# A change to a kernel

A Trainium2 kernel in raw Bass. Each change is traced through the code before it is run; then its result is given, and at the end why.

## The inputs

From the reference program:

~~~python
kernel_name = 'mk_conv_preact_d1_conv_nchw64_r2_933e22'
~~~

The reference program's inputs, by name, type and shape:

~~~text
x: float32 [4, 32, 128, 128]
L0_conv_qw: float32 [32, 32, 3, 3]
L0_conv_qb: float32 [32]
L0_conv_kw: float32 [32, 32, 3, 3]
L0_conv_kb: float32 [32]
L0_conv_vw: float32 [32, 32, 3, 3]
L0_conv_vb: float32 [32]
L0_conv_gq: float32 [128]
L0_conv_bq: float32 [128]
L0_conv_gk: float32 [128]
L0_conv_bk: float32 [128]
L0_conv_gv: float32 [128]
L0_conv_bv: float32 [128]
L0_conv_bias_table: float32 [225, 8]
L0_conv_proj_w: float32 [128, 128]
L0_conv_proj_b: float32 [128]
L0_conv_c1w: float32 [32, 32, 3, 3]
L0_conv_c1b: float32 [32]
L0_conv_c2w: float32 [32, 32, 3, 3]
L0_conv_c2b: float32 [32]
~~~

## The kernel

This version passes the check below. Parts that the changes do not touch are left out, as marked.

~~~python
from contextlib import ExitStack
import numpy as np
import concourse.bass as bass
from concourse import mybir
F32 = mybir.dt.float32
F16 = mybir.dt.float16
BF16 = mybir.dt.bfloat16
ALU = mybir.AluOpType
ACT = mybir.ActivationFunctionType
AX = mybir.AxisListType
RMAX = bass.bass_isa.ReduceOp.max
P = 128
B, C, IMG = 4, 32, 128
WIN = 16
TS = WIN // 2
TOK = TS * TS
E = 4 * C
HEADS = 8
HD = E // HEADS
HP = HEADS // 2
NROW = IMG // WIN
NWIN = IMG // WIN
PAIRS = NROW * NWIN // 2
G = IMG // 2
NT = G * G
HALO = TS + 1
QKV = 3 * E
VW = 2 * HD + 1
GN_EPS = 1e-5
LN_EPS = 1e-5
SCALE = (C // HEADS) ** -0.5
XN_UP = 64.0
W_TOP = 16.0
QK_TOP = 8192.0
LN_BOUND = float(E) ** 0.5
GQ, BQ, GK, BK, EVEN, ODD, GV, BV, PB, C1B, C2B = range(11)
NVEC = 11
T1R = 5
T1N = (G + 1) // T1R
T2R = 8
T2N = G // T2R
def conv_attention(nc, x_al, x_sh, mask, wqkv, bqkv, bias_t, proj_t, vecs, w1, w2, ident, sel_mean, sel_ones, tok_ident, out):
    with ExitStack() as ctx:
        def sb(name, shape, dt=F32):
            return ctx.enter_context(nc.sbuf_tensor(name, shape, dt))
        def psum(name, shape, dt=F32):
            return ctx.enter_context(nc.psum_tensor(name, shape, dt))
        def sem(name):
            return ctx.enter_context(nc.semaphore(name))
        y_ps = [psum(f"y_ps{i}", [P, 512]) for i in range(2)]
        t_ps = psum("t_ps", [P, 2, 2, P])
        s_ps = psum("s_ps", [P, 2, 512])
        pt_ps = psum("pt_ps", [P, HP, P])
        o_ps = psum("o_ps", [P, HP, 2, VW])
        ox_ps = psum("ox_ps", [P, 512])
        vec = sb("vec", [P, NVEC])
        idf = sb("idf", [P, P])
        selm = sb("selm", [P, P])
# ... lines 59 to 71 left out
        w1s = sb("w1s", [P, 4, P])
        w2s = sb("w2s", [P, 4, P])
# ... lines 74 to 80 left out
        s_inv = sb("s_inv", [P, 1])
# ... lines 82 to 84 left out
        xst = sb("xst", [P, NT])
        gst = sb("gst", [P, 8, 6])
        gmv = sb("gmv", [P, 2])
        gm = sb("gm", [P, 8])
        maskr = sb("maskr", [P, HALO * HALO])
        xr = sb("xr", [P, G + 2, G + 2])
        hgrid = sb("hgrid", [P, G + 1, G + 1])
        xf = [sb(f"xf{i}", [P, 512]) for i in range(2)]
        yt = [sb(f"yt{i}", [P, 512]) for i in range(2)]
        xs = [sb(f"xs{i}", [P, NWIN, HALO * HALO]) for i in range(2)]
        xnf = [sb(f"xnf{i}", [P, NWIN, HALO * HALO]) for i in range(2)]
        x_hi = [sb(f"x_hi{i}", [P, 4, NWIN * TOK], F16) for i in range(2)]
        x_lo = [sb(f"x_lo{i}", [P, 4, NWIN * TOK], F16) for i in range(2)]
# ... lines 98 to 122 left out
        loaded_xst = sem("loaded_xst")
        loaded_xs = [sem(f"loaded_xs{i}") for i in range(2)]
        gn_chain = sem("gn_chain")
        gn_pe = sem("gn_pe")
        gn_dve = sem("gn_dve")
        gn_pool = sem("gn_pool")
        image_scaled = sem("image_scaled")
        xr_begun = sem("xr_begun")
        xn_done = sem("xn_done")
        xhi_done = sem("xhi_done")
        xlo_done = sem("xlo_done")
        conv_done = sem("conv_done")
# ... lines 135 to 139 left out
        ln_v = sem("ln_v")
# ... lines 141 to 145 left out
        biased = sem("biased")
# ... lines 147 to 157 left out
        xr_added = sem("xr_added")
        c1_done = sem("c1_done")
        gelu_done = sem("gelu_done")
        h_border = sem("h_border")
        c2_done = sem("c2_done")
        xf_loaded = [sem(f"xf_loaded{i}") for i in range(2)]
        res_added = sem("res_added")
        ln_pow = sem("ln_pow")
        h_rows = sem("h_rows")
        scores_bank = sem("scores_bank")
        y_ready = sem("y_ready")
        stored = [sem(f"stored{i}") for i in range(2)]
        NCONST = 13
        BODY, BODIES = 8, 2
        PROLOGUE = range(-4, BODY)
        EPILOGUE = range(BODY * (1 + BODIES), PAIRS + 4)
        head_pair = [hp for bank in range(2) for hp in range(bank, HP, 2)]
        c_ps = [y_ps[0][:, :], y_ps[1][:, :], s_ps[:, 0, :], s_ps[:, 1, :]]
        def steps(e, b, step):
            for i in PROLOGUE:
                step(i, b * PAIRS, b * (PAIRS // 2), b * NROW, b * (NROW // 2), 0)
            with e.Fori(0, BODIES) as t:
                for i in range(BODY, 2 * BODY):
                    step(i, b * PAIRS + t * BODY, b * (PAIRS // 2) + t * (BODY // 2), b * NROW + t * (BODY // 4),
                         b * (NROW // 2) + t * (BODY // 8), t * (BODY // 4))
            for i in EPILOGUE:
                step(i, b * PAIRS, b * (PAIRS // 2), b * NROW, b * (NROW // 2), 0)
        def at_offset(t, a):
            return t[:, a, :].rearrange("p (w i j) -> p w i j", w=NWIN, i=TS)
        def shifted_groups(t, a):
            g = t[:, :, :].rearrange("p w (i j) -> p w i j", i=HALO)
            return g[:, :, a // 2:a // 2 + TS, a % 2:a % 2 + TS]
        parts_of = ((0,), (1,), (2, 3), ())
        def has(n):
            return 0 <= n < PAIRS
        block = ctx.enter_context(nc.Block())
        @block.sync
        def _(sp):
            for dst, src in ((vec, vecs), (idf, ident), (selm, sel_mean), (ones_f, sel_ones), (tokid, tok_ident),
                             (maskt, mask), (wst, wqkv), (bst, bqkv), (biasS, bias_t), (projw, proj_t),
                             (w1s, w1), (w2s, w2)):
                full = tuple(slice(None) for _ in dst.shape)
                sp.dma_start(dst[full], src).then_inc(loaded_consts, 16)
            with sp.Fori(0, B) as b:
                sp.wait_ge(xr_begun, b + 1)
                sp.dma_start(xst[:, :], x_al[b]).then_inc(loaded_xst, 16)
                for r in range(NROW):
                    if r >= 2:
                        sp.wait_ge(xn_done, b * NROW + r)
                    else:
                        sp.wait_ge(xn_done, b * NROW + 1)
                    sp.dma_start(xs[r % 2][:, :, :], x_sh[b, :, r, :].rearrange("p (w t) -> p w t", w=NWIN)).then_inc(
                        loaded_xs[r % 2], 16)
                for t in range(T2N):
                    if t >= 2:
                        sp.wait_ge(y_ready, b * T2N + (t - 1) + 1)
                    else:
                        sp.wait_ge(y_ready, b * T2N + 1)
                    sp.dma_start(xf[t % 2][:, :], x_al[b, :, 512 * t:512 * (t + 1)]).then_inc(xf_loaded[t % 2], 16)
                    if t >= 1:
                        sp.wait_ge(y_ready, b * T2N + t + 1)
                        sp.dma_start(out[b, :, 512 * (t - 1):512 * t], yt[(t - 1) % 2][:, :]).then_inc(
                            stored[(t - 1) % 2], 16)
                sp.wait_ge(y_ready, b * T2N + T2N + 1)
                sp.dma_start(out[b, :, 512 * (T2N - 1):], yt[(T2N - 1) % 2][:, :]).then_inc(stored[(T2N - 1) % 2], 16)
            for i in range(2):
                sp.wait_ge(stored[i], 16 * B * T2N // 2 + 16)
        @block.vector
        def _(v):
            n = [0]
            def link(ins):
                n[0] += 1
                ins.then_inc(setup_dve, 1)
                v.wait_ge(setup_dve, n[0])
            v.memset(neg_half[:, :], -0.5).then_inc(xr_begun, 1)
            v.memset(wait_slot[:, :], 0.0).then_inc(xn_done, 1)
            v.memset(s_inv[:, :], 0.0).then_inc(res_added, 1)
            v.memset(pbias[:, :], 0.0).then_inc(y_ready, 1)
            v.memset(maskr[:, :], 0.0).then_inc(stored[0], 16)
            v.memset(gm[:, :], 0.0).then_inc(stored[1], 16)
            v.memset(xr[:, :, :], 0.0)
            for t in v_bd:
                v.memset(t[:, :, :, :], 0.0)
# ... lines 241 to 278 left out
            for j in range(3):
                link(v.tensor_copy(b_tmp[:, :], bst[:, :]))
                link(v.tensor_copy(b_parts[32 * j:32 * j + 32, :], b_tmp[32 * j:32 * j + 32, :]))
                link(v.tensor_tensor(bst[:, :], bst[:, :], b_tmp[:, :], ALU.subtract))
            link(v.tensor_scalar(projg[:, :], projw[:, :], vec[:, GV:GV + 1], None, ALU.mult))
            v.wait_ge(setup_pe, 1)
            link(v.tensor_tensor(pbias[:, :], ox_ps[:, 0:1], vec[:, PB:PB + 1], ALU.add))
            v.tensor_copy(amax[:, 0:1], amax_all[:, 0:1]).then_inc(weights_ready, 1)
            with v.Fori(0, B) as b:
                v.wait_ge(loaded_xst, 16 * b + 16)
                for j in range(8):
                    ins = v.bn_stats(gst[:, j, :], xst[:, 512 * j:512 * (j + 1)])
                ins.then_inc(gn_chain, 1)
                v.wait_ge(gn_chain, b * 7 + 1)
                v.tensor_copy(wait_slot[:, :], vec[:, 0:1])
                v.bn_aggr(gmv[:, :], gst[:, :, :]).then_inc(gn_dve, 1)
                v.wait_ge(gn_pe, b * 2 + 1)
                v.tensor_copy(gm[:, 0:1], ox_ps[:, 0:1]).then_inc(gn_chain, 1)
                v.wait_ge(gn_chain, b * 7 + 2)
                v.tensor_tensor(gm[:, 1:2], gmv[:, 0:1], gm[:, 0:1], ALU.subtract).then_inc(gn_chain, 1)
                v.wait_ge(gn_chain, b * 7 + 3)
                v.scalar_tensor_tensor(gm[:, 2:3], gm[:, 1:2], gm[:, 1:2], gmv[:, 1:2], ALU.mult, ALU.add).then_inc(
                    gn_dve, 1)
                v.wait_ge(gn_pe, b * 2 + 2)
                v.tensor_scalar(gm[:, 3:4], ox_ps[:, 0:1], GN_EPS, None, ALU.add).then_inc(gn_dve, 1)
                v.wait_ge(gn_pool, b + 1)
                v.tensor_scalar(maskr[:, :], maskt[:, :], gm[:, 4:5], XN_UP, ALU.mult, ALU.mult).then_inc(gn_chain, 1)
                v.tensor_tensor(gm[:, 5:6], gm[:, 0:1], gm[:, 4:5], ALU.mult).then_inc(gn_chain, 1)
                v.wait_ge(gn_chain, b * 7 + 5)
                v.tensor_tensor(gm[:, 6:7], pbias[:, :], gm[:, 5:6], ALU.subtract).then_inc(gn_chain, 1)
                v.wait_ge(gn_chain, b * 7 + 6)
                v.tensor_scalar(xr[:, 1:G + 1, 1:G + 1], xst[:, :].rearrange("p (i j) -> p i j", i=G),
                                gm[:, 4:5], gm[:, 6:7], ALU.mult, ALU.add).then_inc(xr_begun, 1)
                v.tensor_copy(gm[:, 7:8], gm[:, 6:7]).then_inc(gn_chain, 1)
                def row(r, r0, rr0):
                    v.wait_ge(loaded_xs[r % 2], (rr0 + (r // 2 + 1)) * 16)
                    if r >= 2:
                        v.wait_ge(xlo_done, (r0 + (r - 1)) * 4)
                    v.scalar_tensor_tensor(
                        xnf[r % 2][:, :, :], xs[r % 2][:, :, :], gm[:, 0:1],
                        maskr[:, :].unsqueeze(1).to_broadcast([P, NWIN, HALO * HALO]),
                        ALU.subtract, ALU.mult).then_inc(xn_done, 1)
                def step(i, p0, h0, r0, rr0, row0):
                    if i % 4 == 0 and 2 <= (i + 8) // 4 < NROW:
                        row((i + 8) // 4, r0, rr0)
                    if i % 2 == 1 and has(i + 1):
                        h = (i + 1) // 2
# ... lines 326 to 338 left out
                        v.tensor_tensor(k_lo[h % 2][:, :], qk_t[h % 2][:, 1, :], k_hi[h % 2][:, :],
                                        ALU.subtract).then_inc(qk_split, 1)
                    if has(i + 4):
                        m = i + 4
                        v.wait_ge(conv_done, p0 + (m + 1))
                        if m >= 2:
                            v.wait_ge(ln_scales, p0 + (m - 1))
# ... lines 346 to 348 left out
                        v.wait_ge(ln_stats, p0 + (m + 1))
                        v.tensor_copy(wait_slot[:, :], vec[:, 0:1])
                        for t in range(3):
                            ins = v.bn_aggr(ln_mv[m % 2][:, t, :], ln_st[m % 2][:, t, :])
                        ins.then_inc(ln_moments, 1)
                    if i % 4 == 3 and i >= 7:
                        r = (i - 7) // 4
                        v.wait_ge(proj_done, r0 + (r + 1))
                        rows = xr[:, bass.ds((row0 + r) * TS + 1, TS), 1:G + 1].rearrange("p i (w j) -> p w i j", w=NWIN)
                        v.tensor_tensor(rows, rows, ox_ps[:, :].rearrange("p (w i j) -> p w i j", w=NWIN, i=TS),
                                        ALU.add).then_inc(xr_added, 1)
                    if has(i):
                        v.wait_ge(scores_done, p0 + (i + 1))
                        if i >= 4:
                            v.wait_ge(ptr_done, p0 + (i - 3))
                        v.scalar_tensor_tensor(sc[i % 4][:, :, :, :].rearrange("p (a h) w k -> p a (h w k)", a=2),
                                               s_ps[:, :, 0:256], s_inv[:, 0:1], biasS[:, :, :],
                                               ALU.mult, ALU.add).then_inc(biased, 1)
                        v.wait_ge(biased, p0 + (i + 1))
                        if i >= 2:
                            v.wait_ge(shifted, p0 + (i - 1))
                        v.tensor_reduce(mx[i % 2][:, :, :], sc[i % 4][:, :, :, :], AX.X, ALU.max).then_inc(maxed, 1)
                    if has(i - 2):
# ... lines 372 to 377 left out
                        for par in range(2):
                            q = slice(64 * par, 64 * par + 64)
                            ins = v.tensor_tensor(
                                on[m % 2][q, :, par, :, :],
                                o_ps[q, :, :, HD * par:HD * (par + 1)].rearrange("p h w d -> p w h d"),
                                rs[m % 2][q, :, :].rearrange("p h w -> p w h").unsqueeze(3).to_broadcast(
                                    [64, 2, HP, HD]),
                                ALU.mult)
                        ins.then_inc(normed, 1)
                row(0, b * NROW, b * (NROW // 2))
                row(1, b * NROW, b * (NROW // 2))
                steps(v, b, step)
                v.wait_ge(gelu_done, b * T1N + T1N)
                v.memset(hgrid[64:128, 0:1, :], 0.0)
                v.memset(hgrid[0:64, G:G + 1, :], 0.0).then_inc(h_rows, 1)
                v.wait_ge(h_rows, b + 1)
                for q in range(4):
                    out_of = 0 if q % 2 else G
                    ins = v.memset(hgrid[32 * q:32 * q + 32, :, out_of:out_of + 1], 0.0)
                ins.then_inc(h_border, 1)
                for t in range(T2N):
                    v.wait_ge(c2_done, b * T2N + (t + 1))
                    v.wait_ge(stored[t % 2], (b * (T2N // 2) + t // 2 + 1) * 16)
                    v.scalar_tensor_tensor(yt[t % 2][:, :].rearrange("p (i j) -> p i j", i=T2R),
                                           c_ps[t % 4].rearrange("p (i j) -> p i j", i=T2R), vec[:, C2B:C2B + 1],
                                           xr[:, 1 + T2R * t:1 + T2R * (t + 1), 1:G + 1],
                                           ALU.add, ALU.add).then_inc(res_added, 1)
                    v.wait_ge(res_added, b * T2N + (t + 1) + 1)
                    v.wait_ge(xf_loaded[t % 2], (b * (T2N // 2) + (t // 2 + 1)) * 16)
                    v.tensor_tensor(yt[t % 2][:, :], yt[t % 2][:, :], xf[t % 2][:, :], ALU.add).then_inc(y_ready, 1)
        @block.gpsimd
        def _(pool):
            pool.wait_ge(setup_dve, 2)
            pool.partition_all_reduce(amax_all[:, 0:7], amax[:, 0:7], P, RMAX).then_inc(setup_pool, 1)
            pool.wait_ge(weights_ready, 2)
            with pool.Fori(0, B) as b:
                pool.wait_ge(gn_dve, b * 3 + 3)
                pool.tensor_tensor(gm[:, 4:5], gm[:, 3:4], neg_half[:, 0:1], ALU.pow).then_inc(gn_pool, 1)
                def part(r, a, p0, r0):
                    pool.wait_ge(xhi_done, (r0 + r) * 4 + a + 1)
                    if r >= 2:
                        pool.wait_ge(conv_done, p0 + (4 * r - 4))
                    pool.tensor_tensor(at_offset(x_lo[r % 2], a), shifted_groups(xnf[r % 2], a),
                                       at_offset(x_hi[r % 2], a), ALU.subtract).then_inc(xlo_done, 1)
                def step(i, p0, h0, r0, rr0, row0):
                    if has(i + 4):
                        m = i + 4
                        j = m % 2
                        pool.wait_ge(ln_moments, p0 + (m + 1))
                        if m >= 2:
                            pool.wait_ge(ln_v, p0 + (m - 1))
                        pool.tensor_tensor(ln_ve[j][:, :], ln_mv[j][:, :, 1], eps_y[:, :], ALU.add)
                        pool.tensor_scalar(ln_nm[j][:, :], ln_mv[j][:, :, 0], -1.0, None, ALU.mult).then_inc(
                            ln_var_eps, 1)
                        pool.wait_ge(ln_var_eps, p0 + (m + 1))
                        pool.tensor_tensor(ln_rs[j][:, :], ln_ve[j][:, :], neg_half[:, 0:3], ALU.pow).then_inc(
                            ln_pow, 1)
                        pool.wait_ge(ln_pow, p0 + (m + 1))
                        pool.tensor_tensor(ln_nr[j][:, :], ln_nm[j][:, :], ln_rs[j][:, :], ALU.mult).then_inc(
                            ln_scales, 1)
                    if has(i):
                        pool.wait_ge(maxed, p0 + (i + 1))
                        pool.tensor_tensor(sc[i % 4][:, :, :, :], sc[i % 4][:, :, :, :],
                                           mx[i % 2][:, :, :].unsqueeze(3).to_broadcast([P, HP, 2, TOK]),
                                           ALU.subtract).then_inc(shifted, 1)
                    if 2 <= (i + 8) // 4 < NROW:
                        for a in parts_of[i % 4]:
                            part((i + 8) // 4, a, p0, r0)
                for r in range(2):
                    for a in range(4):
                        part(r, a, b * PAIRS, b * NROW)
                steps(pool, b, step)
        @block.scalar
        def _(act):
            act.wait_ge(weights_ready, 2)
            with act.Fori(0, B) as b:
                def part(r, a, p0, r0):
                    act.wait_ge(xn_done, r0 + (r + 1) + 1)
                    if r >= 2:
                        act.wait_ge(conv_done, p0 + (4 * r - 4))
                    act.activation(at_offset(x_hi[r % 2], a), shifted_groups(xnf[r % 2], a), ACT.Copy).then_inc(
                        xhi_done, 1)
                def step(i, p0, h0, r0, rr0, row0):
                    if 2 <= (i + 8) // 4 < NROW:
                        for a in parts_of[i % 4]:
                            part((i + 8) // 4, a, p0, r0)
                    if i % 2 == 0 and has(i + 2):
                        h = (i + 2) // 2
                        act.wait_ge(tr_done, p0 + (2 * h + 2))
                        if h >= 2:
                            act.wait_ge(qk_split, h0 + (h - 1))
                        for t in range(2):
                            ins = act.activation(qk_t[h % 2][:, t, :], t_ps[:, t, :, :].rearrange("p a n -> p (a n)"),
                                                 ACT.Identity, scale=qk_aff[:, 2 * t:2 * t + 1],
                                                 bias=qk_aff[:, 2 * t + 1:2 * t + 2])
                        ins.then_inc(qkt_done, 1)
                    if has(i - 1):
                        m = i - 1
                        act.wait_ge(ptr_done, p0 + (m + 1))
                        if m >= 2:
                            act.wait_ge(pv_done, p0 + (m - 1))
                        act.activation(pt[m % 2][:, :, :], pt_ps[:, :, :], ACT.Copy).then_inc(pt_copied, 1)
                    if i % 4 == 2 and i >= 6:
                        r = (i - 6) // 4
                        act.wait_ge(ot_done, p0 + (4 * r + 4))
                        if r >= 2:
                            act.wait_ge(proj_done, r0 + (r - 1))
                        act.activation(ot[r % 2][:, :], ox_ps[:, :], ACT.Copy).then_inc(ot_copied, 1)
                    if has(i + 4):
                        m = i + 4
                        j = m % 2
                        act.wait_ge(ln_scales, p0 + (m + 1))
                        if m >= 2:
                            act.wait_ge(tr_done, p0 + (m - 1))
                        for t in range(2):
                            ins = act.activation(qk_n[j][:, t, :], y_ps[j][:, E * t:E * (t + 1)], ACT.Identity,
                                                 scale=ln_rs[j][:, t:t + 1], bias=ln_nr[j][:, t:t + 1])
                        ins.then_inc(ln_qk, 1)
                        if m >= 8:
                            act.wait_ge(pv_done, p0 + (m - 7))
                        for w in range(2):
                            q = slice(64 * w, 64 * w + 64)
                            ins = act.activation(
                                v_bd[m % 8][q, :, w, 0:2 * HD],
                                y_ps[j][q, 2 * E:3 * E].rearrange("p (h d) -> p h d", h=HP), ACT.Identity,
                                scale=ln_rs[j][q, 2:3], bias=ln_nr[j][q, 2:3])
                        ins.then_inc(ln_v, 1)
                    if has(i):
                        act.wait_ge(shifted, p0 + (i + 1))
                        act.activation(sc[i % 4][:, :, :, :], sc[i % 4][:, :, :, :], ACT.Exp).then_inc(exped, 1)
                for r in range(2):
                    for a in range(4):
                        part(r, a, b * PAIRS, b * NROW)
                steps(act, b, step)
                for t in range(T1N):
                    act.wait_ge(c1_done, b * T1N + (t + 1))
                    act.activation(hgrid[:, T1R * t:T1R * (t + 1), :],
                                   c_ps[t % 4][:, 0:T1R * (G + 1)].rearrange("p (i j) -> p i j", i=T1R), ACT.Gelu,
                                   bias=vec[:, C1B:C1B + 1]).then_inc(gelu_done, 1)
        @block.tensor
        def _(pe):
            pe.wait_ge(loaded_consts, 16 * 12)
            pe.matmul(ox_ps[:, 0:1], projw[:, :], vec[:, BV:BV + 1], start=True, stop=True).then_inc(setup_pe, 1)
            pe.wait_ge(weights_ready, 2)
            with pe.Fori(0, B) as b:
                pe.wait_ge(gn_dve, b * 3 + 1)
                pe.matmul(ox_ps[:, 0:1], selm[:, :], gmv[:, 0:1], start=True, stop=True).then_inc(gn_pe, 1)
                pe.wait_ge(gn_dve, b * 3 + 2)
                pe.matmul(ox_ps[:, 0:1], selm[:, :], gm[:, 2:3], start=True, stop=True).then_inc(gn_pe, 1)
                def step(i, p0, h0, r0, rr0, row0):
                    if i % 4 == 3 and i >= 7:
                        r = (i - 7) // 4
                        pe.wait_ge(ot_copied, r0 + (r + 1))
                        pe.matmul(ox_ps[:, :], projg[:, :], ot[r % 2][:, :], start=True, stop=True).then_inc(
                            proj_done, 1)
                    if has(i + 4):
                        m = i + 4
                        r, s = m // 4, m % 4
                        if s == 0:
                            pe.wait_ge(xlo_done, (r0 + (r + 1)) * 4)
                        if m >= 2:
                            pe.wait_ge(ln_v, p0 + (m - 1))
                        else:
                            pe.wait_ge(res_added, b * T2N + 1)
                        y = y_ps[m % 2][:, 0:QKV]
                        pe.matmul(y, ones_b[0:96, :], b_parts[0:96, :], start=True, stop=False)
                        for a in range(4):
                            for xx, ww in ((x_hi, w_hi), (x_hi, w_lo), (x_lo, w_hi)):
                                ins = pe.matmul(y, xx[r % 2][:, a, P * s:P * (s + 1)], ww[:, a, :],
                                                start=False, stop=(a == 3 and xx is x_lo))
                        ins.then_inc(conv_done, 1)
                    if has(i + 3):
                        m = i + 3
                        pe.wait_ge(ln_qk, p0 + (m + 1))
                        if m % 2 == 0 and m >= 2:
                            pe.wait_ge(qkt_done, h0 + m // 2)
                        for t in range(2):
                            ins = pe.transpose(t_ps[:, t, m % 2, :], qk_n[m % 2][:, t, :], idf[:, :])
                        ins.then_inc(tr_done, 1)
                    if has(i):
                        h = i // 2
                        pe.wait_ge(qk_split, h0 + (h + 1))
                        if i >= 1:
                            pe.wait_ge(biased, p0 + i)
                        for hp in range(HP):
                            rows = slice(32 * hp, 32 * hp + 32)
                            if hp >= 2:
                                pe.wait_ge(scores_bank, (p0 + i) * 2 + (hp - 1))
# ... lines 566 to 593 left out
                    if has(i - 3):
                        m = i - 3
                        pe.wait_ge(normed, p0 + (m + 1))
                        if m % 4 == 0 and m >= 4:
                            pe.wait_ge(xr_added, r0 + m // 4)
                        for w in range(2):
                            c0 = P * (m % 4) + TOK * w
                            ins = pe.matmul(ox_ps[:, c0:c0 + TOK], on[m % 2][:, w, :, :, :].rearrange(
                                "p a h d -> p (a h d)"), tokid[:, :], start=True, stop=True)
                        ins.then_inc(ot_done, 1)
                steps(pe, b, step)
                pe.wait_ge(xr_added, b * NROW + NROW)
                pe.wait_ge(ln_v, b * PAIRS + PAIRS)
                pe.wait_ge(biased, b * PAIRS + PAIRS)
                for t in range(T1N):
                    if t >= 4:
                        pe.wait_ge(gelu_done, b * T1N + (t - 3))
                    for a in range(4):
                        ay, ax = a // 2, a % 2
                        ins = pe.matmul(c_ps[t % 4][:, 0:T1R * (G + 1)], w1s[:, a, :],
                                        xr[:, T1R * t + ay:T1R * (t + 1) + ay, ax:ax + G + 1],
                                        start=(a == 0), stop=(a == 3))
                    ins.then_inc(c1_done, 1)
                pe.wait_ge(h_border, b + 1)
                for t in range(T2N):
                    if t >= 4:
                        pe.wait_ge(res_added, b * T2N + (t - 3) + 1)
                    for a in range(4):
                        ay, ax = a // 2, a % 2
                        ins = pe.matmul(c_ps[t % 4], w2s[:, a, :],
                                        hgrid[:, T2R * t + ay:T2R * (t + 1) + ay, ax:ax + G],
                                        start=(a == 0), stop=(a == 3))
                    ins.then_inc(c2_done, 1)
def _phases(n):
    p = np.arange(P)
    return p // (2 * C), p // C % 2, p % C
def _group_weights(w, e_out, shift):
    py, px, ci = _phases(P)
    oy, ox, co = e_out
    wp = np.zeros((P, 4, len(co)), w.dtype)
    for a in range(4):
        ky = (2 * (a // 2) + shift[0] * py[:, None] + shift[1] * oy[None, :] + shift[2]) + 0 * co[None, :]
        kx = (2 * (a % 2) + shift[0] * px[:, None] + shift[1] * ox[None, :] + shift[2]) + 0 * co[None, :]
        ok = (ky >= 0) & (ky < 3) & (kx >= 0) & (kx < 3)
        k, m = np.nonzero(ok)
        wp[k, a, m] = w[co[m], ci[k], ky[k, m], kx[k, m]]
    return wp
def kernel(**inputs):
    import concourse.bacc as _bacc
    from concourse.bass_utils import run_bass_kernel_spmd as _run
    arrays, outputs = _lay_out(inputs)
    nc = _bacc.Bacc("TRN2", target_bir_lowering=False, num_devices=1)
    args = {n: nc.dram_tensor(f"in_{n}_dram", a.shape, mybir.dt.from_np(a.dtype), kind="ExternalInput").ap()
            for n, a in arrays.items()}
    out = nc.dram_tensor("out_0_dram", (B, P, NT), F32, kind="ExternalOutput").ap()
    conv_attention(nc, out=out, **args)
    r = _run(nc, [{f"in_{n}_dram": a for n, a in arrays.items()}], core_ids=[0])
    y = r.results[0]["out_0_dram"].reshape(B, 2, 2, C, G, G)
    return np.ascontiguousarray(y.transpose(0, 3, 4, 1, 5, 2)).reshape(B, C, IMG, IMG)
def _lay_out(inputs):
# ... lines 654 to 656 left out
    x_al = np.ascontiguousarray(xp).reshape(B, P, NT)
    win = xp.reshape(B, 2, 2, C, NROW, TS, NWIN, TS)
    x_sh = np.zeros((B, 2, 2, C, NROW, NWIN, HALO, HALO), x.dtype)
    mask = np.zeros((2, 2, C, HALO, HALO), np.float32)
    for py in range(2):
# ... lines 662 to 664 left out
    x_sh = x_sh.reshape(B, P, NROW, NWIN * HALO * HALO)
# ... lines 666 to 694 left out
    tok_ident = np.tile(np.eye(TOK, dtype=np.float32), (2, 1))
# ... lines 696 to 699 left out
~~~

## The check

Each version is built for the chip and then run in the instruction-level simulator with its race detector on. The run must end, and the outputs must be finite and agree with the reference within bounds. A version can fail by a data race, a semaphore race, a deadlock, NaN or inf, wrong values, a read of memory that it has not written, or a refusal by the build. The simulator fills memory that was never written with NaN and refuses most reads of bytes that still belong to an earlier tile. The race detector takes semaphore waits and drains, with what follows from them, as order. Queue order serves between TensorE's matmuls and transposes, except in the row-tile case below; on another engine it does not order a compute instruction's write after an earlier compute instruction's read, whatever the distance. It also counts as data races, when nothing orders them, two engines on one PSUM bank and 32-partition quadrant, reads included; two matmuls from different row tiles of one tiling mode into one bank and quadrant; and two Pool instructions in which different Q7 cores both read or both write the same 16 partitions, the cores being counted from each operand's start partition. A wait on an engine's compute instruction covers its earlier compute instructions. Most reads of SBUF or PSUM bytes last written under another tensor's name are refused, padding included.

## Change 1, to the kernel above

~~~diff
--- before.py
+++ after.py
@@ -164,6 +164,7 @@
         res_added = sem("res_added")
         ln_pow = sem("ln_pow")
         h_rows = sem("h_rows")
+        h_raw = sem("h_raw")
         scores_bank = sem("scores_bank")
         y_ready = sem("y_ready")
         stored = [sem(f"stored{i}") for i in range(2)]
@@ -187,7 +188,15 @@
         def shifted_groups(t, a):
             g = t[:, :, :].rearrange("p w (i j) -> p w i j", i=HALO)
             return g[:, :, a // 2:a // 2 + TS, a % 2:a % 2 + TS]
+        c1_in = {28: (0,), 29: (1,), 30: (2,), 31: (3,), 32: (4, 5), 33: (6, 7), 34: (8, 9), 35: (10,)}
+        c1_bank = [c_ps[t % (2 if t < 8 else 4)] for t in range(T1N)]
+        RAW1 = 4
+        BORDER1 = 10
         parts_of = ((0,), (1,), (2, 3), ())
+        def images(e, image):
+            with e.Fori(0, B - 1) as b:
+                image(b, True)
+            image(B - 1, False)
         def has(n):
             return 0 <= n < PAIRS
         block = ctx.enter_context(nc.Block())
@@ -198,16 +207,21 @@
                              (w1s, w1), (w2s, w2)):
                 full = tuple(slice(None) for _ in dst.shape)
                 sp.dma_start(dst[full], src).then_inc(loaded_consts, 16)
-            with sp.Fori(0, B) as b:
-                sp.wait_ge(xr_begun, b + 1)
-                sp.dma_start(xst[:, :], x_al[b]).then_inc(loaded_xst, 16)
-                for r in range(NROW):
-                    if r >= 2:
-                        sp.wait_ge(xn_done, b * NROW + r)
-                    else:
-                        sp.wait_ge(xn_done, b * NROW + 1)
-                    sp.dma_start(xs[r % 2][:, :, :], x_sh[b, :, r, :].rearrange("p (w t) -> p w t", w=NWIN)).then_inc(
-                        loaded_xs[r % 2], 16)
+            def row(b, r):
+                if r >= 2:
+                    sp.wait_ge(xn_done, b * NROW + r)
+                else:
+                    sp.wait_ge(xn_done, b * NROW + 1)
+                sp.dma_start(xs[r % 2][:, :, :], x_sh[b, :, r, :].rearrange("p (w t) -> p w t", w=NWIN)).then_inc(
+                    loaded_xs[r % 2], 16)
+            def image(b, followed):
+                for r in range(2, NROW):
+                    row(b, r)
+                if followed:
+                    sp.wait_ge(xr_begun, b + 2)
+                    sp.dma_start(xst[:, :], x_al[b + 1]).then_inc(loaded_xst, 16)
+                    row(b + 1, 0)
+                    row(b + 1, 1)
                 for t in range(T2N):
                     if t >= 2:
                         sp.wait_ge(y_ready, b * T2N + (t - 1) + 1)
@@ -220,6 +234,10 @@
                             stored[(t - 1) % 2], 16)
                 sp.wait_ge(y_ready, b * T2N + T2N + 1)
                 sp.dma_start(out[b, :, 512 * (T2N - 1):], yt[(T2N - 1) % 2][:, :]).then_inc(stored[(T2N - 1) % 2], 16)
+            sp.dma_start(xst[:, :], x_al[0]).then_inc(loaded_xst, 16)
+            row(0, 0)
+            row(0, 1)
+            images(sp, image)
             for i in range(2):
                 sp.wait_ge(stored[i], 16 * B * T2N // 2 + 16)
         @block.vector
@@ -284,14 +302,17 @@
             v.wait_ge(setup_pe, 1)
             link(v.tensor_tensor(pbias[:, :], ox_ps[:, 0:1], vec[:, PB:PB + 1], ALU.add))
             v.tensor_copy(amax[:, 0:1], amax_all[:, 0:1]).then_inc(weights_ready, 1)
-            with v.Fori(0, B) as b:
-                v.wait_ge(loaded_xst, 16 * b + 16)
-                for j in range(8):
-                    ins = v.bn_stats(gst[:, j, :], xst[:, 512 * j:512 * (j + 1)])
-                ins.then_inc(gn_chain, 1)
+            def stats(b, j):
+                if j == 0:
+                    v.wait_ge(loaded_xst, 16 * b + 16)
+                ins = v.bn_stats(gst[:, j, :], xst[:, 512 * j:512 * (j + 1)])
+                if j == 7:
+                    ins.then_inc(gn_chain, 1)
+            def moments(b):
                 v.wait_ge(gn_chain, b * 7 + 1)
                 v.tensor_copy(wait_slot[:, :], vec[:, 0:1])
                 v.bn_aggr(gmv[:, :], gst[:, :, :]).then_inc(gn_dve, 1)
+            def scales(b):
                 v.wait_ge(gn_pe, b * 2 + 1)
                 v.tensor_copy(gm[:, 0:1], ox_ps[:, 0:1]).then_inc(gn_chain, 1)
                 v.wait_ge(gn_chain, b * 7 + 2)
@@ -307,17 +328,28 @@
                 v.wait_ge(gn_chain, b * 7 + 5)
                 v.tensor_tensor(gm[:, 6:7], pbias[:, :], gm[:, 5:6], ALU.subtract).then_inc(gn_chain, 1)
                 v.wait_ge(gn_chain, b * 7 + 6)
-                v.tensor_scalar(xr[:, 1:G + 1, 1:G + 1], xst[:, :].rearrange("p (i j) -> p i j", i=G),
-                                gm[:, 4:5], gm[:, 6:7], ALU.mult, ALU.add).then_inc(xr_begun, 1)
                 v.tensor_copy(gm[:, 7:8], gm[:, 6:7]).then_inc(gn_chain, 1)
-                def row(r, r0, rr0):
-                    v.wait_ge(loaded_xs[r % 2], (rr0 + (r // 2 + 1)) * 16)
-                    if r >= 2:
-                        v.wait_ge(xlo_done, (r0 + (r - 1)) * 4)
-                    v.scalar_tensor_tensor(
-                        xnf[r % 2][:, :, :], xs[r % 2][:, :, :], gm[:, 0:1],
-                        maskr[:, :].unsqueeze(1).to_broadcast([P, NWIN, HALO * HALO]),
-                        ALU.subtract, ALU.mult).then_inc(xn_done, 1)
+            def row(r, r0, rr0, first=False):
+                v.wait_ge(loaded_xs[r % 2], (rr0 + (r // 2 + 1)) * 16)
+                if not first:
+                    v.wait_ge(xlo_done, (r0 + (r - 1)) * 4)
+                v.scalar_tensor_tensor(
+                    xnf[r % 2][:, :, :], xs[r % 2][:, :, :], gm[:, 0:1],
+                    maskr[:, :].unsqueeze(1).to_broadcast([P, NWIN, HALO * HALO]),
+                    ALU.subtract, ALU.mult).then_inc(xn_done, 1)
+            def border(b, done, zeros):
+                v.wait_ge(gelu_done, b * T1N + done)
+                if done == T1N:
+                    rows, edge = slice(T1R * BORDER1, G + 1), hgrid[0:64, G:G + 1, :]
+                else:
+                    rows, edge = slice(0, T1R * BORDER1), hgrid[64:128, 0:1, :]
+                v.memset(edge, 0.0).then_inc(h_rows, 1)
+                v.wait_ge(h_rows, b * 2 + zeros)
+                for q in range(4):
+                    out_of = 0 if q % 2 else G
+                    ins = v.memset(hgrid[32 * q:32 * q + 32, rows, out_of:out_of + 1], 0.0)
+                ins.then_inc(h_border, 1)
+            def image(b, followed):
                 def step(i, p0, h0, r0, rr0, row0):
                     if i % 4 == 0 and 2 <= (i + 8) // 4 < NROW:
                         row((i + 8) // 4, r0, rr0)
@@ -384,17 +416,20 @@
                                     [64, 2, HP, HD]),
                                 ALU.mult)
                         ins.then_inc(normed, 1)
-                row(0, b * NROW, b * (NROW // 2))
-                row(1, b * NROW, b * (NROW // 2))
+                    if i == 0:
+                        v.tensor_scalar(xr[:, 1:G + 1, 1:G + 1], xst[:, :].rearrange("p (i j) -> p i j", i=G),
+                                        gm[:, 4:5], gm[:, 6:7], ALU.mult, ALU.add).then_inc(xr_begun, 1)
+                    if i >= PAIRS - 4 and followed:
+                        stats(b + 1, i - (PAIRS - 4))
                 steps(v, b, step)
-                v.wait_ge(gelu_done, b * T1N + T1N)
-                v.memset(hgrid[64:128, 0:1, :], 0.0)
-                v.memset(hgrid[0:64, G:G + 1, :], 0.0).then_inc(h_rows, 1)
-                v.wait_ge(h_rows, b + 1)
-                for q in range(4):
-                    out_of = 0 if q % 2 else G
-                    ins = v.memset(hgrid[32 * q:32 * q + 32, :, out_of:out_of + 1], 0.0)
-                ins.then_inc(h_border, 1)
+                if followed:
+                    moments(b + 1)
+                border(b, BORDER1, 1)
+                if followed:
+                    scales(b + 1)
+                    row(0, (b + 1) * NROW, (b + 1) * (NROW // 2), first=False)
+                    row(1, (b + 1) * NROW, (b + 1) * (NROW // 2), first=False)
+                border(b, T1N, 2)
                 for t in range(T2N):
                     v.wait_ge(c2_done, b * T2N + (t + 1))
                     v.wait_ge(stored[t % 2], (b * (T2N // 2) + t // 2 + 1) * 16)
@@ -405,20 +440,31 @@
                     v.wait_ge(res_added, b * T2N + (t + 1) + 1)
                     v.wait_ge(xf_loaded[t % 2], (b * (T2N // 2) + (t // 2 + 1)) * 16)
                     v.tensor_tensor(yt[t % 2][:, :], yt[t % 2][:, :], xf[t % 2][:, :], ALU.add).then_inc(y_ready, 1)
+            for j in range(8):
+                stats(0, j)
+            moments(0)
+            scales(0)
+            row(0, 0, 0, first=True)
+            row(1, 0, 0, first=True)
+            images(v, image)
         @block.gpsimd
         def _(pool):
             pool.wait_ge(setup_dve, 2)
             pool.partition_all_reduce(amax_all[:, 0:7], amax[:, 0:7], P, RMAX).then_inc(setup_pool, 1)
             pool.wait_ge(weights_ready, 2)
-            with pool.Fori(0, B) as b:
+            def begin(b, first):
                 pool.wait_ge(gn_dve, b * 3 + 3)
                 pool.tensor_tensor(gm[:, 4:5], gm[:, 3:4], neg_half[:, 0:1], ALU.pow).then_inc(gn_pool, 1)
-                def part(r, a, p0, r0):
-                    pool.wait_ge(xhi_done, (r0 + r) * 4 + a + 1)
-                    if r >= 2:
-                        pool.wait_ge(conv_done, p0 + (4 * r - 4))
-                    pool.tensor_tensor(at_offset(x_lo[r % 2], a), shifted_groups(xnf[r % 2], a),
-                                       at_offset(x_hi[r % 2], a), ALU.subtract).then_inc(xlo_done, 1)
+                for r in range(2):
+                    for a in range(4):
+                        part(r, a, b * PAIRS, b * NROW, first)
+            def part(r, a, p0, r0, first=False):
+                pool.wait_ge(xhi_done, (r0 + r) * 4 + a + 1)
+                if r >= 2 or not first:
+                    pool.wait_ge(conv_done, p0 + (4 * r - 4))
+                pool.tensor_tensor(at_offset(x_lo[r % 2], a), shifted_groups(xnf[r % 2], a),
+                                   at_offset(x_hi[r % 2], a), ALU.subtract).then_inc(xlo_done, 1)
+            def image(b, followed):
                 def step(i, p0, h0, r0, rr0, row0):
                     if has(i + 4):
                         m = i + 4
@@ -443,20 +489,30 @@
                     if 2 <= (i + 8) // 4 < NROW:
                         for a in parts_of[i % 4]:
                             part((i + 8) // 4, a, p0, r0)
-                for r in range(2):
-                    for a in range(4):
-                        part(r, a, b * PAIRS, b * NROW)
                 steps(pool, b, step)
+                if followed:
+                    begin(b + 1, False)
+            begin(0, True)
+            images(pool, image)
         @block.scalar
         def _(act):
             act.wait_ge(weights_ready, 2)
-            with act.Fori(0, B) as b:
-                def part(r, a, p0, r0):
-                    act.wait_ge(xn_done, r0 + (r + 1) + 1)
-                    if r >= 2:
-                        act.wait_ge(conv_done, p0 + (4 * r - 4))
-                    act.activation(at_offset(x_hi[r % 2], a), shifted_groups(xnf[r % 2], a), ACT.Copy).then_inc(
-                        xhi_done, 1)
+            def begin(b, first):
+                for r in range(2):
+                    for a in range(4):
+                        part(r, a, b * PAIRS, b * NROW, first)
+            def part(r, a, p0, r0, first=False):
+                act.wait_ge(xn_done, r0 + (r + 1) + 1)
+                if r >= 2 or not first:
+                    act.wait_ge(conv_done, p0 + (4 * r - 4))
+                act.activation(at_offset(x_hi[r % 2], a), shifted_groups(xnf[r % 2], a), ACT.Copy).then_inc(
+                    xhi_done, 1)
+            def c1_out(b, t):
+                rows = hgrid[:, T1R * t:T1R * (t + 1), :]
+                act.wait_ge(c1_done, b * T1N + (t + 1))
+                act.activation(rows, c1_bank[t][:, 0:T1R * (G + 1)].rearrange("p (i j) -> p i j", i=T1R), ACT.Gelu,
+                               bias=vec[:, C1B:C1B + 1]).then_inc(gelu_done, 1)
+            def image(b, followed):
                 def step(i, p0, h0, r0, rr0, row0):
                     if 2 <= (i + 8) // 4 < NROW:
                         for a in parts_of[i % 4]:
@@ -505,25 +561,53 @@
                     if has(i):
                         act.wait_ge(shifted, p0 + (i + 1))
                         act.activation(sc[i % 4][:, :, :, :], sc[i % 4][:, :, :, :], ACT.Exp).then_inc(exped, 1)
-                for r in range(2):
-                    for a in range(4):
-                        part(r, a, b * PAIRS, b * NROW)
+                    for t in c1_in.get(i, ()):
+                        if t < RAW1:
+                            act.wait_ge(c1_done, b * T1N + (t + 1))
+                            act.activation(hgrid[:, T1R * t:T1R * (t + 1), :],
+                                           c1_bank[t][:, 0:T1R * (G + 1)].rearrange("p (i j) -> p i j", i=T1R),
+                                           ACT.Identity, bias=vec[:, C1B:C1B + 1]).then_inc(h_raw, 1)
+                        else:
+                            if t == RAW1:
+                                act.wait_ge(h_raw, b * RAW1 + RAW1)
+                                for u in range(RAW1):
+                                    rows = hgrid[:, T1R * u:T1R * (u + 1), :]
+                                    act.activation(rows, rows, ACT.Gelu).then_inc(gelu_done, 1)
+                            c1_out(b, t)
                 steps(act, b, step)
-                for t in range(T1N):
-                    act.wait_ge(c1_done, b * T1N + (t + 1))
-                    act.activation(hgrid[:, T1R * t:T1R * (t + 1), :],
-                                   c_ps[t % 4][:, 0:T1R * (G + 1)].rearrange("p (i j) -> p i j", i=T1R), ACT.Gelu,
-                                   bias=vec[:, C1B:C1B + 1]).then_inc(gelu_done, 1)
+                for t in range(11, T1N):
+                    c1_out(b, t)
+                if followed:
+                    begin(b + 1, False)
+            begin(0, True)
+            images(act, image)
         @block.tensor
         def _(pe):
             pe.wait_ge(loaded_consts, 16 * 12)
             pe.matmul(ox_ps[:, 0:1], projw[:, :], vec[:, BV:BV + 1], start=True, stop=True).then_inc(setup_pe, 1)
             pe.wait_ge(weights_ready, 2)
-            with pe.Fori(0, B) as b:
-                pe.wait_ge(gn_dve, b * 3 + 1)
-                pe.matmul(ox_ps[:, 0:1], selm[:, :], gmv[:, 0:1], start=True, stop=True).then_inc(gn_pe, 1)
-                pe.wait_ge(gn_dve, b * 3 + 2)
-                pe.matmul(ox_ps[:, 0:1], selm[:, :], gm[:, 2:3], start=True, stop=True).then_inc(gn_pe, 1)
+            def mean_of_phases(b, n, of):
+                pe.wait_ge(gn_dve, b * 3 + n)
+                pe.matmul(ox_ps[:, 0:1], selm[:, :], of, start=True, stop=True).then_inc(gn_pe, 1)
+            def c1(b, t):
+                pe.wait_ge(xr_added, b * NROW + min((T1R * (t + 1) - 1) // TS, NROW - 1) + 1)
+                if t < 2:
+                    pe.wait_ge(ln_v, b * PAIRS + PAIRS - 1 + t)
+                elif t - 2 < RAW1:
+                    pe.wait_ge(h_raw, b * RAW1 + (t - 1))
+                elif t in (10, 11):
+                    pe.wait_ge(biased, b * PAIRS + PAIRS)
+                elif t == 12:
+                    pe.wait_ge(gelu_done, b * T1N + 9)
+                else:
+                    pe.wait_ge(gelu_done, b * T1N + (t - 1))
+                for a in range(4):
+                    ay, ax = a // 2, a % 2
+                    ins = pe.matmul(c1_bank[t][:, 0:T1R * (G + 1)], w1s[:, a, :],
+                                    xr[:, T1R * t + ay:T1R * (t + 1) + ay, ax:ax + G + 1],
+                                    start=(a == 0), stop=(a == 3))
+                ins.then_inc(c1_done, 1)
+            def image(b, followed):
                 def step(i, p0, h0, r0, rr0, row0):
                     if i % 4 == 3 and i >= 7:
                         r = (i - 7) // 4
@@ -537,7 +621,7 @@
                             pe.wait_ge(xlo_done, (r0 + (r + 1)) * 4)
                         if m >= 2:
                             pe.wait_ge(ln_v, p0 + (m - 1))
-                        else:
+                        elif m == 0:
                             pe.wait_ge(res_added, b * T2N + 1)
                         y = y_ps[m % 2][:, 0:QKV]
                         pe.matmul(y, ones_b[0:96, :], b_parts[0:96, :], start=True, stop=False)
@@ -546,6 +630,8 @@
                                 ins = pe.matmul(y, xx[r % 2][:, a, P * s:P * (s + 1)], ww[:, a, :],
                                                 start=False, stop=(a == 3 and xx is x_lo))
                         ins.then_inc(conv_done, 1)
+                    for t in c1_in.get(i, ()):
+                        c1(b, t)
                     if has(i + 3):
                         m = i + 3
                         pe.wait_ge(ln_qk, p0 + (m + 1))
@@ -602,20 +688,17 @@
                                 "p a h d -> p (a h d)"), tokid[:, :], start=True, stop=True)
                         ins.then_inc(ot_done, 1)
                 steps(pe, b, step)
-                pe.wait_ge(xr_added, b * NROW + NROW)
-                pe.wait_ge(ln_v, b * PAIRS + PAIRS)
-                pe.wait_ge(biased, b * PAIRS + PAIRS)
-                for t in range(T1N):
-                    if t >= 4:
-                        pe.wait_ge(gelu_done, b * T1N + (t - 3))
-                    for a in range(4):
-                        ay, ax = a // 2, a % 2
-                        ins = pe.matmul(c_ps[t % 4][:, 0:T1R * (G + 1)], w1s[:, a, :],
-                                        xr[:, T1R * t + ay:T1R * (t + 1) + ay, ax:ax + G + 1],
-                                        start=(a == 0), stop=(a == 3))
-                    ins.then_inc(c1_done, 1)
-                pe.wait_ge(h_border, b + 1)
+                c1(b, 11)
+                if followed:
+                    mean_of_phases(b + 1, 1, gmv[:, 0:1])
+                c1(b, 12)
+                if followed:
+                    mean_of_phases(b + 1, 2, gm[:, 2:3])
                 for t in range(T2N):
+                    if t == 0:
+                        pe.wait_ge(h_border, b * 2 + 1)
+                    if T2R * (t + 1) + 1 > T1R * BORDER1:
+                        pe.wait_ge(h_border, b * 2 + 2)
                     if t >= 4:
                         pe.wait_ge(res_added, b * T2N + (t - 3) + 1)
                     for a in range(4):
@@ -624,6 +707,9 @@
                                         hgrid[:, T2R * t + ay:T2R * (t + 1) + ay, ax:ax + G],
                                         start=(a == 0), stop=(a == 3))
                     ins.then_inc(c2_done, 1)
+            mean_of_phases(0, 1, gmv[:, 0:1])
+            mean_of_phases(0, 2, gm[:, 2:3])
+            images(pe, image)
 def _phases(n):
     p = np.arange(P)
     return p // (2 * C), p // C % 2, p % C
~~~

### Trace

1. The diff, hunk by hunk.
- New semaphore `h_raw`. New `c1_in`, `c1_bank`, `RAW1 = 4`, `BORDER1 = 10`. `images` runs B-1 looped images plus a last one.
- SP: `xst` and rows 0 and 1 of image b+1 load before image b's output phase. The loads of image 0 come first.
- DVE: `stats`, `moments` and `scales` become functions, and `row` moves out of the loop. The `xr` fill moves to step i == 0. Stats of b+1 run at i 28..35. `border` runs twice, with two `h_rows` and two `h_border` increments per image.
- Pool and ACT: `begin(b + 1, False)` comes after image b. ACT takes conv1 tiles inside the steps, with raw Identity for t < 4 and an in-place Gelu later.
- PE: `c1` runs inside steps 28..35, with tiles 11 and 12 after them. The first group-norm matmul into `ox_ps` sits between them, the second after tile 12. The conv m = 1 wait is dropped, and the conv2 waits are rewritten.

2. Constants: PAIRS = 32, NROW = 8, T1N = 65 // 5 = 13, T2N = 8, and the epilogue is i = 24..35. `c1_in` covers tiles 0..10 at i = 28..35. Banks for tiles 0..7 alternate `y_ps[0]`, `y_ps[1]`. Tiles 8..12 take `c_ps[0]`, `[1]`, `[2]`, `[3]`, `[0]`, that is y0, y1, s0, s1, y0.

3. SP loads. Image 0's `xst` has no earlier reader in the printed lines. For b+1 the line `sp.wait_ge(xr_begun, b + 2)` needs the initial increment plus b+1 fills, so image b's fill has read `xst`. Row (b+1, 0) waits `xn_done` at 8(b+1)+1, so all 8 rows of image b are consumed. Row (b, 2) waits 8b+2, which is row 0. One load per buffer is in flight, so each `loaded_xs` value has one meaning.

4. Does the late `xr` fill reach its reader at i = 7? Between them DVE waits on its own `biased` at i = 1..6, and a wait covers earlier instructions. PE's conv1 reads of the previous image are covered by `c2_done`. DVE's own conv2 reads are covered by its `res_added` waits. The fill reads `gm[:, 6:7]` before `scales(b+1)` rewrites it, with many own-engine waits between, and `gm[:, 4:5]` before Pool's `begin(b+1)` rewrites it behind `gn_dve` 3(b+1)+3.

5. Group-norm counts. `gn_chain` gets 1 (stats) + 1 + 1 + 2 + 1 + 1 = 7 per image, and the waits at 7b+1, +2, +3, +5, +6 match. `gn_dve` gets 3 and `gn_pe` 2. PE's write to `ox_ps[:, 0:1]` follows `c1(b, 11)`, whose `xr_added` wait is 8b + min(59 // 8, 7) + 1 = 8b+8, so DVE's last read of `ox_ps` is done. ACT's last read is covered by `ot_copied` at i = 35.

6. Row reuse. `row(0, 8(b+1), ...)` waits `xlo_done` at (8(b+1)-1)*4, so row 6 has left `xnf[0]`. Row 1 waits 8(b+1)*4. `part` for r = 0 waits `conv_done` at 32(b+1)-4, which is m = 27, the last user of `x_hi[0]`. For r = 1 it waits 32(b+1). These are exact. Conv m = 1 without its `res_added` wait follows m = 0 on the PE queue, and m = 0's wait covers both banks.

7. Conv1 reads of `xr`. Tile t reads rows 5t..5t+5, and row 5t+5 belongs to window row (5t+4) // 8. Tile 0 needs 0, tile 6 needs 34 // 8 = 4, and tile 12 is clamped to 7. The wait uses the same formula, and later adds touch only higher rows.

8. Conv1 bank waits. Tile 0 waits `ln_v` 31 (m = 30 was the last user of y0), and tile 1 waits 32. Tile 2 waits `h_raw` 1 and tile 5 waits `h_raw` 4 (tile 3 evacuated). Tile 6 waits `gelu_done` 5 (tile 4), tile 8 waits 7 (tile 6), and tile 9 waits 8 (tile 7). Tiles 10 and 11 wait `biased` 32. Tile 12 waits 9 (tile 8). Every conv1 overwrite is covered.

9. Can these waits lock up? PE at i = 31 wants `h_raw` 2, from ACT i = 29. At i = 32 tile 5 wants `h_raw` 4, from ACT i = 31, which needs the scores of PE i = 31. At i = 34 tile 9 wants `gelu_done` 8, from ACT i = 33. ACT's copy of `ox_ps` at i = 34 wants `ot_done` from the end of PE i = 34, and PE waits for nothing later. DVE's `scales(b+1)` needs PE's two means, Pool's `begin` and ACT tile 9, none of which waits on DVE's second border. The pt transposes lie in left-out lines. The printed waits show no cycle.

10. In-place Gelu: `act.wait_ge(h_raw, b * RAW1 + RAW1)` orders the read after ACT's raw writes. Borders: after `gelu_done` 13b+10, rows 0..49 are complete (10 tiles of 5), and the first border writes only rows 0..49. The second takes rows 50..64 after 13b+13. `h_rows` waits 2b+1 and 2b+2 separate the corner overlaps.

11. Conv2 data waits. Tile t reads `hgrid` rows 8t..8t+8. The second `h_border` wait applies when 8(t+1)+1 > 50. At t = 5 this is 49 and false, with rows 40..48 complete. At t = 6 it is 57 and true. The reads of `hgrid` are therefore correct.

12. Conv2 bank waits: who last used `c_ps[t % 4]` when t = 0..3? The removed line `pe.wait_ge(h_border, b + 1)` stood behind `gelu_done` 13b+13, so it also proved all conv1 banks evacuated. Now t = 0 waits only `pe.wait_ge(h_border, b * 2 + 1)`, which follows `gelu_done` 13b+10, meaning tiles 0..9. Conv2 t = 0 writes `c_ps[0]` = `y_ps[0]`, where `c1(b, 12)` has just left its result for ACT's `c1_out(b, 12)` (`gelu_done` 13b+13). Likewise t = 2 writes `c_ps[2]` (tile 10, 13b+11) and t = 3 writes `c_ps[3]` (tile 11, 13b+12). Only t = 1 is covered, since tile 9 is count 10.

13. Does another path order them? The wait `if t >= 4: pe.wait_ge(res_added, ...)` does not apply. The means wait `gn_dve` 3(b+1)+1 and +2. Those DVE instructions come before `border(b, T1N, 2)` in `image`, so they carry nothing beyond `gelu_done` 13b+10. In the last image not even these are there. ACT's `c1_out(b, 12)` waits for `c1_done`, which orders it after conv1 tile 12 but not before conv2 tile 0. The PSUM page of the Trainium skill says that a TensorE write and a ScalarE read on one bank and quadrant at once is a collision, to be guarded by bank with semaphores. Here all four quadrants of the bank are shared.

14. Weighing. The orders through `xr`, `ox_ps`, `xnf`, `x_hi` and the semaphore counts hold, and no cycle or illegal operand appears. The unordered pair of conv2 tile 0's matmul and ACT's Gelu of conv1 tile 12 on `y_ps[0]` exists in every image. The same holds for tiles 2 and 3 against conv1 tiles 10 and 11. Wrong values could follow, but the race detector should meet the pair first. The forecast is a data race on a PSUM bank in image 0.

Verdict before the run: it fails with a data race (chance of passing: 4 in 100).

### Result

The version failed with a data race.

~~~text
PsumBankConflict: PSUM bank conflict (core 0): PE WRITE(s_ps) and the earlier Activation READ(s_ps) both use PSUM bank 3, partitions 0-31, and nothing orders them: the earlier instruction is Activation instruction #279 and engine PE is only synchronized with Activation instructions through #278.
Prior Instruction I-3696 : ACT Activation wait:S[c1_done]>=R[Activation_tmp_3693] out=[dt.float32@hgrid_set+3250:[[4225, 128], [1, 325]]] in=[dt.float32@s_ps_set:[[1024, 128], [1, 325]], dt.float32@vec_set+9:[[11, 128], [1, 1]], 1, 0] func=ActivationFunctionType.Gelu  update:S[gelu_done]++1
Current Instruction I-6133 :  PE Matmult out=[dt.float32@s_ps_set:[[1024, 128], [1, 512]]] in=[dt.float32@hgrid_set+1040:[[4225, 128], [65, 8], [1, 64]], dt.float32@w2s_set:[[512, 128], [1, 128]]] start_tensor_calc=True stop_tensor_calc=False tile_size=(128, 128) tile_position=(0, 0) 
~~~

## Trying a fix

Step 12 found this: the Matmult reading `hgrid_set+1040` (16 * 65) is conv2 tile 2, and Activation #279, writing `hgrid_set+3250` (50 * 65), is the Gelu of conv1 tile 10 on `s_ps`. One `gelu_done` wait for all 13 tiles before conv2 tile 0 is needed, since tile 12 holds `y_ps[0]`.

~~~diff
--- before.py
+++ after.py
@@ -698,4 +698,5 @@
                     if t == 0:
                         pe.wait_ge(h_border, b * 2 + 1)
+                        pe.wait_ge(gelu_done, b * T1N + T1N)
                     if T2R * (t + 1) + 1 > T1R * BORDER1:
                         pe.wait_ge(h_border, b * 2 + 2)
~~~

The count 13b+13 is reached when `c1_out(b, 12)` ends, so PE is ordered after the Gelus of conv1 tiles 10, 11 and 12 before conv2 writes any bank. PE has already issued both means and tile 12, and `c1_out` needs nothing from conv2, so no cycle arises. The second border may still run beside conv2 tiles 0 to 3. The remaining risk is a second fault in the image handover or in left-out lines, which the first conflict would have hidden. Chance of passing: 88 in 100.

The patched version passed the check.

With the added `gelu_done` wait the run found no unordered pair; the patched version was not run on a chip. In this bank order the wait is no stricter than the fault asks, because tile 0 comes first and takes the bank of conv1 tile 12. Conv2 could overlap the last Gelus only if it began on another bank, such as `c_ps[1]`, with a wait for each bank's own Gelu. "both means" is false for the last image, where `if followed` skips them.

## Why change 1 failed

The rule comes from the check and the PSUM page of the Trainium skill: TensorE and ScalarE on one bank and quadrant need a semaphore order. Before the change, the single `h_border` wait behind all 13 Gelus supplied it for every bank. On a chip an overlap raises `PSUM_COLLISION`, and conv2 t = 0 could also overwrite tile 12 before its Gelu (not run).

The trace in hindsight. Step 12 decided it, and it listed the reported pair. Step 13 closed the other paths. Step 14 put tile 12 on `y_ps[0]` foremost; the message names tile 10 on `s_ps`, likely because PE reached t = 2 before ACT reached tile 12. Reaching conv2 t = 2 shows that image 0's steps and first border did not lock up before it. Step 9 left the pt transposes open for lack of printed lines, and the patched version, with the same `c1_in` schedule, ran to the end, which supports its finding of no cycle.

To carry over. When one wait at the end of a phase is split into an early and a late one so the next phase can start sooner, recount which PSUM banks the early count frees, as well as which data rows it completes, and compare them with the first banks the next phase writes.
